# A change to a kernel

A Trainium2 kernel in raw Bass. Each change is traced through the code before it is run; then its result is given, and at the end why.

## The inputs

From the reference program:

~~~python
kernel_name = 'mk_decoder_preln_d1_seqx_r8_5ca915'
~~~

The reference program's inputs, by name, type and shape:

~~~text
x: float32 [8, 256, 128]
ctx_1024: float32 [8, 256, 128]
L0_attn_latent_queries: float32 [1, 64, 16, 8]
L0_attn_W_k: float32 [128, 128]
L0_attn_W_v: float32 [128, 128]
L0_attn_W_g: float32 [1024, 128]
L0_attn_W_p: float32 [128, 128]
L0_xattn_igate_kernel: float32 [384, 4]
L0_xattn_igate_bias: float32 [4]
L0_xattn_fgate_kernel: float32 [384, 4]
L0_xattn_fgate_bias: float32 [4]
L0_xattn_rms_scale: float32 [32]
L0_ffn_gate_w: float32 [8, 128]
L0_ffn_we_gate: float32 [8, 128, 128]
L0_ffn_we_up: float32 [8, 128, 128]
L0_ffn_we_down: float32 [8, 128, 128]
L0_ffn_ws_gate: float32 [256, 128]
L0_ffn_ws_up: float32 [256, 128]
L0_ffn_ws_down: float32 [128, 256]
~~~

## The kernel

This version passes the check below. Parts that the changes do not touch are left out, as marked.

~~~python
from contextlib import ExitStack
import numpy as np
import concourse.bass as bass
from concourse import mybir
ALU = mybir.AluOpType
ACT = mybir.ActivationFunctionType
AX_X = mybir.AxisListType.X
F32 = mybir.dt.float32
BF16 = mybir.dt.bfloat16
U32 = mybir.dt.uint32
F32R = mybir.dt.float32r
B, T, C = 8, 256, 128
P = 128
TT = T // P
NT = B * TT
H, L, D = 16, 64, 8
HP = H // 2
NH, HD = 4, 32
BH = B * NH
E, I = 8, 128
NSH = 2
CAP = 640
BLK = 4
NB = NT // BLK
WV = 2 * D + 1
VCOLS = HP * TT * WV
LN_EPS = 1e-5
RMS_EPS = 1e-6
ATTN_DVE_STEPS = 15
MIX_DVE_STEPS = 8
NEG = -1.0e30
WARM = 16
def constants():
# ... lines 34 to 39 left out
    return {
# ... lines 41 to 43 left out
        "latent_mask": np.tile(latent, (1, 8)).astype(np.float32),
        "causal_mask": np.where(i[:, None] <= i[None, :], 0.0, NEG).astype(np.float32),
        "before": (i[:, None] < i[None, :]).astype(np.float32),
        "expert_ids": np.tile(np.repeat(np.arange(E), NT)[None, :], (P, 1)).astype(np.float32),
    }
class Chain:
    def __init__(self, eng, sem):
        self.eng, self.sem, self.total, self.base, self.k = eng, sem, 0, 0, 0
    def loop(self, t, per):
        self.total += self.k
        self.base, self.per, self.k = self.total + t * per, per, 0
    def end(self, n):
        assert self.k == self.per, f"steps in the loop: {self.k}"
        self.total += n * self.per
        self.base, self.k = self.total, 0
    def count(self, ins):
        self.k += 1
        ins.then_inc(self.sem, 1)
    def wait(self):
        self.eng.wait_ge(self.sem, self.base + self.k)
    def step(self, ins):
        self.count(ins)
        self.wait()
def decoder_layer(nc, a, out):
    scale = 1.0 / float(np.sqrt(D))
    qk_scale = 1.0 / float(np.sqrt(HD))
    with ExitStack() as ctx:
        def sb(name, shape, dt=F32):
            return ctx.enter_context(nc.sbuf_tensor(name, shape, dt))
        def pb(name, shape):
            return ctx.enter_context(nc.psum_tensor(name, shape, F32))
        def sem(name):
            return ctx.enter_context(nc.semaphore(name))
# ... lines 77 to 96 left out
        before, before_b = sb("before_s", [P, P]), sb("before_b", [P, P], BF16)
# ... lines 98 to 106 left out
        ve1, ve2, ve3 = (sb(f"ve{i}", [P, TT]) for i in (1, 2, 3))
        rs1, rs2, rs3 = (sb(f"rs{i}", [P, TT]) for i in (1, 2, 3))
        nb1, nb2, nb3 = (sb(f"nb{i}", [P, TT]) for i in (1, 2, 3))
        xn1, xn2, xn3 = (sb(f"xn{i}", [P, TT, C]) for i in (1, 2, 3))
        xnT, xkT = sb("xnT", [C, T]), sb("xkT", [C, P])
        xn_hi, xn_lo = sb("xn_hi", [C, T], F32R), sb("xn_lo", [C, T], F32R)
# ... lines 113 to 151 left out
        ps3, ps4 = pb("ps3", [P, 512]), pb("ps4", [P, 512])
# ... lines 153 to 164 left out
        var1_v, var2_v, var3_v = sem("var1_v"), sem("var2_v"), sem("var3_v")
        rs1_p, rs2_p, rs3_p = sem("rs1_p"), sem("rs2_p"), sem("rs3_p")
        xn1_a, xn2_a, xn3_a = sem("xn1_a"), sem("xn2_a"), sem("xn3_a")
        kT_v, v_a, gsub_v, ssub_v, at_v, lat_v, wn_v, x1_v = (sem(n) for n in ("kT_v", "v_a", "gsub_v", "ssub_v", "at_v", "lat_v", "wn_v", "x1_v"))
        kkv_v, gt_mm, gT_a, gates_mm, gr_a, flog_a, m_v, em_a, emT_mm, emT_a, cs_v, gi_p, giT_mm, giT_a, neg_v, dif_p = (
            sem(n) for n in ("kkv_v", "gt_mm", "gT_a", "gates_mm", "gr_a", "flog_a", "m_v", "em_a", "emT_mm", "emT_a", "cs_v", "gi_p", "giT_mm", "giT_a", "neg_v", "dif_p"))
        d_mm, qk_mm, d_a, c_v, pv_mm, hs_a, ht_mm = (sem(n) for n in ("d_mm", "qk_mm", "d_a", "c_v", "pv_mm", "hs_a", "ht_mm"))
        var4_v, y_v, y2_p, x2_p, x3_mm, x3_a = (
            sem(n) for n in ("var4_v", "y_v", "y2_p", "x2_p", "x3_mm", "x3_a"))
# ... lines 174 to 192 left out
        GROUPS = (range(0, B - 2), range(B - 2, B))
# ... lines 194 to 217 left out
        def _(pool):
# ... lines 219 to 235 left out
            def scale_bias(var_ready, b, mv, ve, rs, nb, applied, done):
                pool.wait_ge(var_ready, b + 1)
                if isinstance(b, int) and b > 0:
                    pool.wait_ge(applied, b)
                own.count(pool.tensor_tensor(nb, mv[:, :, 0], minus[:], ALU.mult))
                own.step(pool.tensor_tensor(ve, mv[:, :, 1], ln_eps[:], ALU.add))
                own.step(pool.tensor_tensor(rs, ve, mhalf[:, 0:TT], ALU.pow))
                pool.tensor_tensor(nb, nb, rs, ALU.mult).then_inc(done, 1)
            mh4 = mhalf[:].rearrange("p (n h) -> p n h", n=TT)
            def low_part(b):
                pool.wait_ge(xnT_a, b + 1)
                pool.tensor_tensor(xn_lo[:], xnT[:], xn_hi[:].bitcast(F32), ALU.subtract).then_inc(xnlo_p, 1)
            def attn_step(t, front=True, nxt=True, tail=True):
                if front:
                    low_part(t + 1)
                if nxt:
                    scale_bias(var1_v, t + 2, mv1, ve1[:], rs1[:], nb1[:], xn1_a, rs1_p)
                if tail:
                    scale_bias(var2_v, t - 1, mv2, ve2[:], rs2[:], nb2[:], xn2_a, rs2_p)
            scale_bias(var1_v, 0, mv1, ve1[:], rs1[:], nb1[:], xn1_a, rs1_p)
            low_part(0)
# ... lines 257 to 270 left out
            def key_rows(i):
                pool.wait_ge(cs_v, i + 1)
                if i:
                    pool.wait_ge(giT_mm, i)
                pool.tensor_tensor(gi[:], gr[i][0:BH, :], cs[:], ALU.subtract).then_inc(gi_p, 1)
                pool.wait_ge(gi_p, i + 1)
                own.step(pool.tensor_tensor(dif[:], gi[:, P:T], gi[:, 0:P], ALU.subtract))
                own.step(pool.tensor_copy(dif3[i][0:BH, :], dif[:]))
                own.step(pool.tensor_tensor(dif_r[:], dif[:], dif3[i][0:BH, :], ALU.subtract))
            def key_low(i):
                own.step(pool.tensor_copy(dif_b[:], dif_r[:]))
                own.step(pool.tensor_copy(dif3[i][BH:2 * BH, :], dif_b[:]))
                pool.tensor_tensor(dif3[i][2 * BH:3 * BH, :], dif_r[:], dif_b[:], ALU.subtract).then_inc(dif_p, 1)
                pool.wait_ge(dif_p, i + 1)
# ... lines 285 to 288 left out
            def mix_step(t):
                b = t - 2
                if 0 <= b < B:
                    pool.wait_ge(var4_v, b + 1)
                    own.step(pool.tensor_tensor(ve4[:], v4[:], rms_eps[:], ALU.add))
                    own.step(pool.tensor_tensor(rs4[:], ve4[:], mh4, ALU.pow))
                    pool.wait_ge(y_v, b + 1)
                    pool.tensor_tensor(y2.rearrange("p n (h d) -> p (n h) d", h=NH), y1[:].rearrange("p n (h d) -> p (n h) d", h=NH),
                                       rs4[:].rearrange("p n h -> p (n h)").unsqueeze(2).to_broadcast([P, TT * NH, HD]),
                                       ALU.mult).then_inc(y2_p, 1)
                    pool.wait_ge(y2_p, b + 1)
                    pool.tensor_tensor(x[:, tiles(b), :], x[:, tiles(b), :], y2, ALU.add).then_inc(x2_p, 1)
                if 0 <= t - 3 < B:
                    scale_bias(var3_v, t - 3, mv3[(t - 3) % 2], ve3[:], rs3[:], nb3[:], xn3_a, rs3_p)
            for t in range(B + 3):
                mix_step(t)
# ... lines 305 to 308 left out
            def sum_experts(k, first, experts=E):
                for e in range(1, experts):
                    pool.wait_ge(yw_v, k * E + e + 1)
                    if e > 1:
                        pool.wait_ge(acc_p, k * (E - 1) + e - 1)
                    elif not first:
                        pool.wait_ge(fin_v, k)
                    pool.tensor_tensor(acc[:], acc[:] if e > 1 else yw[0][:], yw[e % 2][:], ALU.add).then_inc(acc_p, 1)
# ... lines 317 to 321 left out
        def _(act):
# ... lines 323 to 327 left out
            def copy_gates(b):
                act.wait_ge(gt_mm, b + 1)
                if isinstance(b, int) and b >= GROUPS[1][0]:
                    act.wait_ge(gates_mm, 1)
                act.copy(gT[:].rearrange("p n (g b h) -> p (n g) b h", g=2, b=B)[:, :, bass.ds(b, 1), :],
                         gates_ps.rearrange("p (a o h) -> p a o h", o=1, h=NH)).then_inc(gT_a, 1)
            def gate_rows(i):
                act.wait_ge(gates_mm, i + 1)
                act.wait_ge(rows_ld, 16 * len(rows_loads))
                act.activation(gr[i][:], group_rows, ACT.Identity, bias=gate_bias[:]).then_inc(gr_a, 1)
            def log_parts(i):
                f = slice(BH, 2 * BH)
                act.wait_ge(gr_a, i + 1)
                own.step(act.activation(f_abs[f, :], gr[i][f, :], ACT.Abs))
                own.step(act.activation(f_exp[f, :], f_abs[f, :], ACT.Exp, scale=-1.0))
                act.activation(f_log[f, :], f_exp[f, :], ACT.Ln, bias=1.0).then_inc(flog_a, 1)
            def exp_m(i):
                act.wait_ge(m_v, i + 1)
                if i:
                    act.wait_ge(emT_mm, i)
                act.activation(em[:], m_row[:], ACT.Exp, scale=-1.0).then_inc(em_a, 1)
            def exp_gates(b, n, first):
                act.wait_ge(gsub_v, 2 * b + n + 1)
                if not first:
                    act.wait_ge(et_mm, 2 * b + n - 1)
                act.activation(g_exp[:, n, :], g_sub[:, n, :], ACT.Exp, scale=scale).then_inc(ge_a, 1)
            def copy_xnT(b):
                act.wait_ge(xn_mm, b + 1)
                act.copy(xkT[:].rearrange("c (n t) -> c n t", n=TT), ps3[:, 0:T].rearrange("c (n t) -> c n t", n=TT)[:, :, 0:L])
                act.copy(xn_hi[:], ps3[:, 0:T])
                act.copy(xnT[:], ps3[:, 0:T]).then_inc(xnT_a, 1)
            def normalise(t, rs, nb, xn, ready, done):
                act.wait_ge(ready, t + 1)
                for n in range(TT):
                    ins = act.activation(xn[:, n, :], x[:, t * TT + n, :], ACT.Identity, bias=nb[:, n:n + 1], scale=rs[:, n:n + 1])
                ins.then_inc(done, 1)
            normalise(0, rs1, nb1, xn1, rs1_p, xn1_a)
            copy_xnT(0)
            act.wait_ge(zero_p, 1)
            def copy_qT(b):
                act.wait_ge(q_mm, b + 1)
                act.copy(qT[:, toks(b)], ps3[:, T:2 * T]).then_inc(qT_a, 1)
            def step(t, front=True, nxt=True, tail=True, q=True):
                if front:
                    act.wait_ge(kT_v, t + 1)
                    if tail:
                        act.wait_ge(at_mm, t)
                    vps = ps3[:, 2 * P:3 * P].rearrange("q (p j) -> q p j", p=HP)
                    va = vaug[:, 0:HP * TT * WV].rearrange("q (p n j) -> q p n j", p=HP, n=TT)
                    act.copy(va[0:64, :, 0, 0:2 * D], vps[0:64])
                    act.copy(va[64:128, :, 1, 0:2 * D], vps[64:128]).then_inc(v_a, 1)
                if q:
                    normalise(t - 2, rs2, nb2, xn2, rs2_p, xn2_a)
                if nxt:
                    normalise(t + 1, rs1, nb1, xn1, rs1_p, xn1_a)
                if front and not tail:
                    exp_gates(t, 0, True)
                if front:
                    act.wait_ge(ssub_v, t + 1)
                    if tail:
                        act.wait_ge(pt_mm, t)
                    act.activation(prob[:], s_sub[:], ACT.Exp, scale=scale).then_inc(p_a, 1)
                if tail:
                    act.wait_ge(wt_mm, t)
                    act.copy(wu[:].rearrange("p g t -> p (g t)"), ps4[:]).then_inc(wu_a, 1)
                if q:
                    copy_qT(t - 2)
                if front and tail:
                    exp_gates(t, 0, False)
                if q:
                    copy_gates(t - 2)
                def copy_pT():
                    act.wait_ge(pt_mm, t + 1)
                    if tail:
                        act.wait_ge(at_mm, t)
                    act.copy(pT[:], ps1[:]).then_inc(pT_a, 1)
                def copy_wnT():
                    act.wait_ge(wn_mm, t)
                    act.copy(wnT[:], ps4[:, 0:T]).then_inc(wnT_a, 1)
                def copy_eT(n, ps):
                    act.wait_ge(et_mm, 2 * t + n + 1)
                    act.copy(eT[:, :, n * P:(n + 1) * P], ps[:].rearrange("p (h t) -> p h t", h=HP)).then_inc(eT_a, 1)
                gates_first = not tail
                if nxt:
                    act.wait_ge(g_mm, 2 * t + 2)
                    copy_xnT(t + 1)
                elif front:
                    copy_pT()
                    gate_rows(0)
                    copy_wnT()
                    log_parts(0)
                    exp_gates(t, 1, False)
                if front:
                    if tail:
                        act.wait_ge(wt_mm, t)
                    if gates_first:
                        copy_eT(0, ps0)
                    if nxt:
                        copy_pT()
                    if not gates_first:
                        copy_eT(0, ps0)
                if tail and nxt:
                    copy_wnT()
                if front:
                    if nxt:
                        exp_gates(t, 1, not tail)
                    copy_eT(1, ps2)
            step(0, tail=False, q=False)
            step(1, q=False)
            with act.Fori(2, B - 1) as t:
                step(t)
            step(B - 1, nxt=False)
            def copy_xT(b):
                act.wait_ge(x3_mm, b + 1)
                act.copy(xT[:, toks(b)], ps3[:, 0:T])
                act.copy(x_hi[:, toks(b)], ps3[:, 0:T]).then_inc(x3_a, 1)
            def copy_q_last(b):
                act.wait_ge(q_mm, b + 1)
                act.copy(qT[:, toks(b)], ps3[:, T:2 * T]).then_inc(qT_a, 1)
            def decays(b, h):
                act.wait_ge(d_mm, NH * b + h + 1)
                if b:
                    act.wait_ge(c_v, NH * (b - 1) + h + 1)
                act.wait_ge(giT_a, group_of(b) + 1)
                act.activation(decay[:, h, :], halves(ps0, h)[:, 0:T + P], ACT.Exp, bias=giT[:, NH * b + h:NH * b + h + 1]).then_inc(d_a, 1)
            group_cols = lambda i: slice(NH * GROUPS[i][0], NH * GROUPS[i][-1] + NH)
            def copy_gi(i):
                act.wait_ge(giT_mm, i + 1)
                act.copy(giT[:, group_cols(i)], ps3[:, 2 * T - BH:2 * T][:, group_cols(i)]).then_inc(giT_a, 1)
            def copy_em(i):
                act.wait_ge(emT_mm, i + 1)
                act.copy(emT[:, :, group_cols(i)],
                         ps3[:, T:T + TT * BH].rearrange("p (n r) -> p n r", n=TT)[:, :, group_cols(i)]).then_inc(emT_a, 1)
            def evacuate(b):
                act.wait_ge(pv_mm, b + 1)
                if b:
                    act.wait_ge(ht_mm, b)
                act.activation(hs[:], ps3[:, 0:T], ACT.Identity, scale=rms_c[:])
                act.activation(sqT, ps3[:, 0:T], ACT.Square)
                act.copy(ss, ps3[:, T:2 * T]).then_inc(hs_a, 1)
            def mix_step(t, after=None):
                if 1 <= t <= 2:
                    copy_gates(B - 3 + t)
                if t < B:
                    decays(t, 2)
                    decays(t, 3)
                if t == 2:
                    gate_rows(1)
                if t >= 4:
                    normalise(t - 4, rs3, nb3, xn3, rs3_p, xn3_a)
                if 1 <= t <= B:
                    evacuate(t - 1)
                if t == 2:
                    log_parts(1)
                if t + 1 < B:
                    decays(t + 1, 0)
                    decays(t + 1, 1)
                if after:
                    after()
                if t == 1:
                    copy_q_last(B - 1)
                if t == 4:
                    exp_m(1)
                if t >= 4:
                    copy_xT(t - 4)
                if t == 4:
                    copy_gi(1)
                    copy_em(1)
            exp_m(0)
            copy_gi(0)
            decays(0, 0)
            decays(0, 1)
            act.wait_ge(wt_mm, B)
            act.copy(wu[:].rearrange("p g t -> p (g t)"), ps4[:]).then_inc(wu_a, 1)
            decays(0, 2)
            decays(0, 3)
            normalise(B - 2, rs2, nb2, xn2, rs2_p, xn2_a)
            act.wait_ge(wn_mm, B)
            act.copy(wnT[:], ps4[:, 0:T]).then_inc(wnT_a, 1)
            copy_em(0)
            decays(1, 0)
            decays(1, 1)
            copy_q_last(B - 2)
            normalise(B - 1, rs2, nb2, xn2, rs2_p, xn2_a)
            def silu(n, par):
                act.wait_ge(gu_mm, n + 1)
                if not (isinstance(n, int) and n < 2):
                    act.wait_ge(hh_v, n - 1)
                act.activation(si[par][:], halves(ps0, par), ACT.Silu).then_inc(si_a, 1)
            for t in range(1, B - 1):
                mix_step(t)
            mix_step(B - 1, after=lambda: silu(0, 0))
            mix_step(B, after=lambda: silu(1, 1))
            normalise(B - 3, rs3, nb3, xn3, rs3_p, xn3_a)
            silu(2, 0)
            copy_xT(B - 3)
            silu(3, 1)
            silu(4, 0)
            normalise(B - 2, rs3, nb3, xn3, rs3_p, xn3_a)
            copy_xT(B - 2)
            normalise(B - 1, rs3, nb3, xn3, rs3_p, xn3_a)
            silu(5, 1)
            copy_xT(B - 1)
            act.wait_ge(lsub_v, 1)
            act.activation(lexp, lsub, ACT.Exp).then_inc(lexp_a, 1)
            for n in range(6, NSH * NB):
                silu(n, n % 2)
            with act.Fori(0, NB) as k:
                for e in range(E):
                    silu(routed(k, e), e % 2)
        @block.vector
        def _(dve):
            own = Chain(dve, dve_own)
            tt = dve.tensor_tensor
            def stats(b, bn):
                for n in range(TT):
                    own.count(dve.bn_stats(bn[:, n, :], x[:, b * TT + n, :]))
            def moments(bn, mv, done):
                for n in range(TT):
                    ins = dve.bn_aggr(mv[:, n, :], bn[:, n, :])
                    if n < TT - 1:
                        own.count(ins)
                ins.then_inc(done, 1)
            dve.wait_ge(x0_ld, 16)
            stats(0, bn1)
            own.wait()
            moments(bn1, mv1, var1_v)
            for j in range(2):
                half = slice(512 * j, 512 * j + 512)
                if j == 0:
                    dve.wait_ge(wg_ld, 16)
                dve.tensor_copy(wg_hi[:, half], wg[:, half]).then_inc(wghi_v, 1)
            for j in range(2):
                half = slice(512 * j, 512 * j + 512)
                dve.wait_ge(wghi_v, j + 1)
                tt(wg_lo[:, half], wg[:, half], wg_hi[:, half].bitcast(F32), ALU.subtract).then_inc(wglo_v, 1)
            dve.wait_ge(ident_ld, 16)
            own.step(dve.tensor_copy(ident_b[:], ident[:]))
            eye = ident[:].rearrange("p (h l) -> p h l", h=2)
            own.step(tt(rep_b[:].rearrange("p (h l) -> p h l", h=2), eye[:, 0:1, :].to_broadcast([P, 2, L]),
                        eye[:, 1:2, :].to_broadcast([P, 2, L]), ALU.add))
            dve.wait_ge(mask_ld, 16 * len(mask_loads))
            own.step(dve.tensor_copy(latent_mask_b[:], latent_mask[:]))
            own.step(dve.tensor_copy(causal_b[:], causal[:]))
            own.step(dve.tensor_copy(before_b[:], before[:]))
            dve.tensor_copy(pick_h[:], ident[:].rearrange("p (h d) -> p h d", h=NH)[:, :, 0]).then_inc(const_v, 1)
            dve.tensor_reduce(ones_h[:], ident[:].rearrange("p (h d) -> p h d", h=NH), AX_X, ALU.add).then_inc(const_v, 1)
            for part in range(3):
                dve.tensor_copy(pick[BH * part:BH * part + BH], ident[0:BH, 0:BH]).then_inc(const_v, 1)
            def subtract_max(ps, n_groups, mx, dst, ready, count, used, used_count, done):
                dve.wait_ge(ready, count)
                if used is not None:
                    dve.wait_ge(used, used_count)
                v = ps[:].rearrange("p (g l) -> p g l", g=n_groups)
                own.step(dve.tensor_reduce(mx, v, AX_X, ALU.max))
                tt(dst.rearrange("p (g l) -> p g l", g=n_groups), v, mx.unsqueeze(2).to_broadcast([P, n_groups, L]),
                   ALU.subtract).then_inc(done, 1)
            def keys(b, nxt=True):
                if nxt:
                    stats(b + 1, bn1)
                dve.wait_ge(kv_mm, b + 1)
                if not (isinstance(b, int) and b == 0):
                    dve.wait_ge(s_mm, b)
                own.step(tt(k1[:], ps3[:, 0:P], cos[:], ALU.mult))
                own.step(tt(k2[:], ps3[:, P:2 * P], sin[:], ALU.mult))
                tt(kT[:], k1[:], k2[:], ALU.add).then_inc(kT_v, 1)
                if nxt:
                    moments(bn1, mv1, var1_v)
            def weights(t):
                dve.wait_ge(wtr_mm, t)
                w = ps4[:].rearrange("p (g j) -> p g j", j=32)
                own.step(dve.reciprocal(w_rden[:].rearrange("p (g h) -> p g h", h=2), w[:, :, 2 * D:2 * D + 2]))
                tt(wn[:].rearrange("p n (g h d) -> p (n g) h d", h=2, d=D),
                   w[:, :, 0:2 * D].rearrange("p g (h d) -> p g h d", h=2),
                   w_rden[:].rearrange("p (g h) -> p g h", h=2).unsqueeze(3).to_broadcast([P, TT * HP, 2, D]),
                   ALU.mult).then_inc(wn_v, 1)
            def attn_residual(t):
                dve.wait_ge(pr_mm, t)
                tt(x[:, tiles(t - 1), :], x[:, tiles(t - 1), :], ps4[:, 0:T].rearrange("p (n c) -> p n c", n=TT),
                   ALU.add).then_inc(x1_v, 1)
                dve.wait_ge(x1_v, t)
            def step(t, front=True, nxt=2, tail=True, rows=None):
                first = not tail
                if front:
                    if first:
                        subtract_max(ps0, H, g_max[:, 0, :], g_sub[:, 0, :], g_mm, 2 * t + 1,
                                     None if first else ge_a, 2 * t - 1, gsub_v)
                    subtract_max(ps1, 16, s_max[:], s_sub[:], s_mm, t + 1, None if first else p_a, t, ssub_v)
                    if not first:
                        subtract_max(ps0, H, g_max[:, 0, :], g_sub[:, 0, :], g_mm, 2 * t + 1,
                                     None if first else ge_a, 2 * t - 1, gsub_v)
                if tail:
                    weights(t)
                if front:
                    subtract_max(ps2, H, g_max[:, 1, :], g_sub[:, 1, :], g_mm, 2 * t + 2,
                                 None if first else ge_a, 2 * t, gsub_v)
                if nxt:
                    keys(t + 1, nxt=nxt == 2)
                if front:
                    dve.wait_ge(at_mm, t + 1)
                    av = ps1[:].rearrange("q (p w) -> q p w", p=HP)
                    den = av[:, :, 0:TT * WV].rearrange("q p (n j) -> q p n j", n=TT)[:, :, :, 2 * D]
                    own.step(dve.reciprocal(a_rden[:], den))
                    for h2 in range(2):
                        r = slice(64 * h2, 64 * h2 + 64)
                        chunks = av[r, :, 0:TT * WV].rearrange("q p (n j) -> q p n j", n=TT)
                        ins = tt(a_n[r], chunks[:, :, :, D * h2:D * h2 + D], a_rden[r].unsqueeze(3).to_broadcast([64, HP, TT, D]), ALU.mult)
                        if h2 < 1:
                            own.count(ins)
                    ins.then_inc(at_v, 1)
                if tail and not rows:
                    attn_residual(t)
                if front:
                    own.wait()
# ... lines 642 to 644 left out
                    own.count(tt(lat[0:64, :, 0:D], a_n[0:64, :, 0, :], a_n[0:64, :, 1, :], ALU.add))
                if tail and not rows:
                    stats(t - 1, bn2)
                    own.wait()
# ... lines 649 to 658 left out
            def scan_rows(i):
                dve.wait_ge(flog_a, i + 1)
                own.step(dve.scalar_tensor_tensor(out=logf[:], in0=gr[i][f, :], scalar=0.0, in1=f_log[f, :],
                                                  op0=ALU.min, op1=ALU.subtract))
                if i:
                    dve.wait_ge(gi_p, i)
                dve.tensor_tensor_scan(cs[:], logf[:], zeros[:], 0.0, ALU.add, ALU.add).then_inc(cs_v, 1)
                if i:
                    dve.wait_ge(em_a, i)
                dve.tensor_tensor_scan(m_row[:], logf[:], gr[i][0:BH, :], -3.0e38, ALU.add, ALU.max).then_inc(m_v, 1)
            def neg_rows(i):
                dve.wait_ge(m_v, i + 1)
                own.step(tt(neg[:], cs[:], m_row[:], ALU.subtract))
                own.step(dve.tensor_copy(neg3[i][0:BH, 0:T], neg[:]))
                own.step(tt(neg_r[:], neg[:], neg3[i][0:BH, 0:T], ALU.subtract))
            def neg_low(i):
                own.step(dve.tensor_copy(neg3[i][BH:2 * BH, 0:T], neg_r[:]))
                own.step(tt(neg3[i][2 * BH:3 * BH, 0:T], neg_r[:], neg3[i][BH:2 * BH, 0:T], ALU.subtract))
                dve.tensor_copy(neg3[i][:, T:T + P], neg3[i][:, P:T]).then_inc(neg_v, 1)
# ... lines 678 to 694 left out
            def low_part(b):
                dve.wait_ge(x3_a, b + 1)
                tt(x_lo[:, toks(b)], xT[:, toks(b)], x_hi[:, toks(b)].bitcast(F32), ALU.subtract).then_inc(xlo_v, 1)
            def weigh(b, h):
                dve.wait_ge(qk_mm, b + 1)
                dve.wait_ge(d_a, NH * b + h + 1)
                if b > 1 and h == 0:
                    dve.wait_ge(pv_mm, b - 1)
                dve.scalar_tensor_tensor(out=cc[b % 2][:, h, :], in0=score_bank(h)[:, 0:T + P], scalar=qk_scale,
                                         in1=decay[:, h, :], op0=ALU.mult, op1=ALU.mult).then_inc(c_v, 1)
# ... lines 705 to 719 left out
            def mixed_moments(b):
                dve.wait_ge(x2_p, b + 1)
                stats(b, bn3)
                own.wait()
                if b > 1:
                    dve.wait_ge(rs3_p, b - 1)
                moments(bn3, mv3[b % 2], var3_v)
            def mix_step(t):
                if t < B:
                    for h in range(NH):
                        weigh(t, h)
                if t >= 5:
                    low_part(t - 5)
                if 1 <= t <= B:
                    normaliser(t - 1)
                if t >= 2:
                    mixed_moments(t - 2)
                if t == 2:
                    scan_rows(1)
                if t == 3:
                    neg_rows(1)
                if t == 4:
                    neg_low(1)
# ... lines 743 to 755 left out
            def hidden(n, slot):
                dve.wait_ge(si_a, n + 1)
                if not (isinstance(n, int) and n < 4):
                    dve.wait_ge(dn_mm, n - 3)
                tt(hh[slot], halves(ps1, slot), si[slot % 2], ALU.mult).then_inc(hh_v, 1)
            def add_shared(k):
                dve.wait_ge(dn_mm, NSH * (k + 1))
                dve.wait_ge(xn3_a, min(B, (k + 1) * BLK // TT))
                xb = x[:, k * BLK:(k + 1) * BLK, :]
                tt(xb, xb, halves(ps2, 1).rearrange("p (n c) -> p n c", n=BLK), ALU.add).then_inc(sx_v, 1)
# ... lines 766 to 819 left out
            def places():
                dve.wait_ge(cnt_mm, 1)
                flat = lambda v: v.rearrange("p e n -> p (e n)")
                own.step(dve.tensor_copy(flat(tot), ps4[:, 3 * P:4 * P]))
                own.step(dve.tensor_tensor_scan(flat(pre), flat(carry[:]), flat(tot), 0.0, ALU.mult, ALU.add))
                own.step(tt(flat(pre), flat(pre), flat(tot), ALU.subtract))
                own.step(tt(flat(pos), ps4[:, 2 * P:3 * P], flat(pre), ALU.add))
                dve.scalar_tensor_tensor(out=comb, in0=pos, scalar=float(CAP), in1=ow,
                                         op0=ALU.is_lt, op1=ALU.mult).then_inc(comb_v, 1)
                dve.wait_ge(sx_v, NB)
                dve.wait_ge(comb_v, 1)
            def weighted(k, e, first=False):
                dve.wait_ge(dn_mm, routed(k, e) + 1)
                if not first or e >= 2:
                    dve.wait_ge(acc_p, k * (E - 1) + max(e - 2, 1) if e >= 2 else k * (E - 1))
                tt(yw[e % 2], halves(ps2, e).rearrange("p (n c) -> p n c", n=BLK),
                   comb[:, e, bass.ds(k * BLK, BLK)].unsqueeze(2).to_broadcast([P, BLK, C]), ALU.mult).then_inc(yw_v, 1)
            def finish(k):
                xb = x[:, bass.ds(k * BLK, BLK), :]
                dve.wait_ge(acc_p, (k + 1) * (E - 1))
                tt(xb, xb, acc, ALU.add).then_inc(fin_v, 1)
            def experts(k, first):
                for e in range(0, E, 2):
                    if e or not first:
                        hidden(routed(k, e), e % 4)
                        hidden(routed(k, e + 1), e % 4 + 1)
# ... lines 846 to 850 left out
                    if e:
                        weighted(k, e - 2, first)
                        weighted(k, e - 1, first)
                    elif not first:
                        weighted(k - 1, E - 2)
                        weighted(k - 1, E - 1)
# ... lines 857 to 869 left out
        def _(pe):
            mm = pe.matmul
            def gates_of(b):
                pe.wait_ge(rows_ld, 16 * len(rows_loads))
                pe.wait_ge(kkv_v, 1)
                pe.wait_ge(qT_a, b + 1)
                for n in range(TT):
                    cols = bass.ds(b * T + n * P, P)
                    out_n = gates_ps[:, 2 * NH * n:2 * NH * n + 2 * NH].rearrange("p (g h) -> p g h", g=2)
                    mm(out_n, ctxT[:, cols], gate_cols(kk), start=True, stop=False)
                    ins = mm(out_n, qT[:, cols], gate_cols(kq), start=False, stop=True)
                ins.then_inc(gt_mm, 1)
            def gate_rows(i):
                pe.wait_ge(gT_a, GROUPS[i][-1] + 2)
                for n in range(TT):
                    ins = pe.transpose(ps3[0:2 * BH, n * P:n * P + P], gT[:, n, :], ident[:])
                ins.then_inc(gates_mm, 1)
            def transpose_em(i):
                pe.wait_ge(em_a, i + 1)
                for n in range(TT):
                    ins = pe.transpose(ps3[:, T + n * BH:T + (n + 1) * BH], em[:, n * P:(n + 1) * P], ident[0:BH, 0:BH])
                ins.then_inc(emT_mm, 1)
            def transpose_gi(i):
                pe.wait_ge(gi_p, i + 1)
                pe.transpose(ps3[:, 2 * T - BH:2 * T], gi[:, 0:P], ident[0:BH, 0:BH]).then_inc(giT_mm, 1)
            def transpose_xn(b):
                pe.wait_ge(xn1_a, b + 1)
                for n in range(TT):
                    ins = pe.transpose(ps3[:, n * P:(n + 1) * P], xn1[:, n, :], ident[:])
                ins.then_inc(xn_mm, 1)
# ... lines 900 to 905 left out
            def keys_values(b):
                pe.wait_ge(xnT_a, b + 1)
                mm(ps3[:, 0:P], wk[:], xkT[:], start=True, stop=True)
                mm(ps3[:, P:2 * P], wkr[:], xkT[:], start=True, stop=True)
                mm(ps3[:, 2 * P:3 * P], xkT[:], wv[:], start=True, stop=True).then_inc(kv_mm, 1)
            keys_values(0)
            pe.wait_ge(wglo_v, 2)
            def heads(t, later):
                pe.wait_ge(eT_a, 2 * t)
                pe.wait_ge(lat_v, t)
                if later:
                    pe.wait_ge(x1_v, t - 1)
                for p in range(HP):
                    r = 32 * (p % 4)
                    ins = mm(ps4[r:r + 32, T * (p // 4):T * (p // 4) + T], lat[:, p, :], eT[:, p, :],
                             start=True, stop=True)
                ins.then_inc(wt_mm, 1)
            def transpose_heads(t):
                pe.wait_ge(wu_a, t)
                for n in range(TT):
                    for g in range(2):
                        ins = pe.transpose(ps4[:, (2 * n + g) * P:(2 * n + g + 1) * P], wu[:, g, n * P:(n + 1) * P], ident[:])
                ins.then_inc(wtr_mm, 1)
            def transpose_wn(t):
                pe.wait_ge(wn_v, t)
                for n in range(TT):
                    ins = pe.transpose(ps4[:, n * P:(n + 1) * P], wn[:, n, :], ident[:])
                ins.then_inc(wn_mm, 1)
            def project(t):
                pe.wait_ge(wnT_a, t)
                for n in range(TT):
                    ins = mm(ps4[:, n * P:(n + 1) * P], wnT[:, n * P:(n + 1) * P], wp[:], start=True, stop=True)
                ins.then_inc(pr_mm, 1)
            def transpose_xn2(b):
                pe.wait_ge(xn2_a, b + 1)
                pe.wait_ge(gT_a, b + 1)
                for n in range(TT):
                    ins = pe.transpose(ps3[:, T + n * P:T + n * P + P], xn2[:, n, :], ident[:])
                ins.then_inc(q_mm, 1)
            def step(t, front=True, nxt=True, tail=True, q=True):
                first = not tail
                def gates(n, ps):
                    if not first:
                        pe.wait_ge(eT_a, 2 * t - 1 + n)
                    for j in range(2):
                        for i, (xp, wp_) in enumerate(((xn_hi, wg_hi), (xn_hi, wg_lo), (xn_lo, wg_hi))):
                            ins = mm(ps[:, 512 * j:512 * j + 512], xp[:, n * P:(n + 1) * P], wp_[:, 512 * j:512 * j + 512],
                                     start=(i == 0), stop=(i == 2))
                    ins.then_inc(g_mm, 1)
                if front and first:
                    pe.wait_ge(xnlo_p, t + 1)
                    gates(0, ps0)
                if front:
                    pe.wait_ge(kT_v, t + 1)
                    if first:
                        pe.wait_ge(const_v, 5)
                        pe.wait_ge(zero_p, 1)
                        pe.wait_ge(attn_ld, 16 * len(attn_loads))
                    if not first:
                        pe.wait_ge(at_v, t)
                    sides = [(ps1[:, 512 * i:512 * i + 512], slice(64 * i, 64 * i + 64)) for i in range(2)]
# ... lines 967 to 972 left out
                    ins.then_inc(s_mm, 1)
                if front and not first:
                    pe.wait_ge(xnlo_p, t + 1)
                    gates(0, ps0)
                if tail:
                    heads(t, q)
                if q:
                    pe.wait_ge(v_a, t + 1)
                    transpose_xn2(t - 2)
                if front:
                    gates(1, ps2)
                if tail:
                    transpose_heads(t)
                if q and not nxt:
                    gates_of(t - 2)
                if nxt:
                    if q:
                        pe.wait_ge(qT_a, t - 1)
                    else:
                        pe.wait_ge(v_a, t + 1)
                    transpose_xn(t + 1)
                if q and nxt:
                    gates_of(t - 2)
                def transpose_gates(n, ps):
                    pe.wait_ge(ge_a, 2 * t + n + 1)
                    for p in range(HP):
                        ins = pe.transpose(ps[:, p * P:(p + 1) * P], g_exp[:, n, p * P:(p + 1) * P], ident[:])
                    ins.then_inc(et_mm, 1)
                gates_first = first
                if front:
                    if gates_first:
                        transpose_gates(0, ps0)
                    pe.wait_ge(p_a, t + 1)
                    for p in range(HP):
                        ins = pe.transpose(ps1[:, p * P:(p + 1) * P], prob[:, p * P:(p + 1) * P], ident[:])
                    ins.then_inc(pt_mm, 1)
                    if not nxt:
                        gate_rows(0)
                    if not gates_first:
                        transpose_gates(0, ps0)
                if tail:
                    transpose_wn(t)
                if nxt:
                    keys_values(t + 1)
                if front:
                    pe.wait_ge(pT_a, t + 1)
                    for p in range(HP):
                        w = p * TT * WV
                        ins = mm(ps1[:, p * P:p * P + TT * WV], pT[:, p * P:(p + 1) * P], vaug[:, w:w + TT * WV], start=True, stop=True)
                    ins.then_inc(at_mm, 1)
                if tail:
                    project(t)
                if front:
                    transpose_gates(1, ps2)
            step(0, tail=False, q=False)
            step(1, q=False)
            for t in range(2, B - 1):
                step(t)
            step(B - 1, nxt=False)
            def decay_logs(b, h):
                if b or h > 1:
                    pe.wait_ge(d_a, NH * b + h - 1)
                g, r, d = group_of(b), pick[:, NH * b + h:NH * b + h + 1].to_broadcast([3 * BH, P]), halves(ps0, h)
                if b == GROUPS[g][0] and h == 0:
                    pe.wait_ge(neg_v, g + 1)
                    pe.wait_ge(dif_p, g + 1)
                mm(d[:, 0:T + P], r, neg3[g][:], start=True, stop=True)
                mm(d[:, T:T + P], dif3[g][:], r, start=False, stop=True, skip_group_check=True)
                corners = d[:, 0:T + P].rearrange("p (n t) -> p n t", t=P)[:, 0:TT + 1:TT, :]
                mm(corners, ident_b[:], causal_b[:].unsqueeze(1).to_broadcast([P, TT, P]), start=False, stop=True,
                   skip_group_check=True).then_inc(d_mm, 1)
            def scores(b):
                if b:
                    pe.wait_ge(c_v, NH * b)
                for n in range(TT):
                    for h in range(NH):
                        rows = slice(HD * h, HD * h + HD)
                        cols = slice(0, T) if n == 0 else slice(T, T + P)
                        ins = mm(score_bank(h)[:, cols], ctxT[rows, b * T + n * P:b * T + n * P + P], qT[rows, b * T + n * P:(b + 1) * T],
                                 start=(n == 0), stop=True, skip_group_check=True)
                ins.then_inc(qk_mm, 1)
            def weigh_values(b):
                pe.wait_ge(c_v, NH * (b + 1))
                if b == 0:
                    pe.wait_ge(val_ld, 16)
                    pe.wait_ge(gT_a, B)
                elif b == 1:
                    pe.wait_ge(gr_a, 2)
                elif b == 4:
                    pe.wait_ge(emT_a, 2)
                elif b > 4:
                    pe.wait_ge(x3_a, b - 3)
                for src, col in ((vall, 0), (None, T)):
                    for n in range(TT):
                        for h in range(NH):
                            rows = slice(HD * h, HD * h + HD)
                            w = ones_f[:] if src is None else src[:, b * TT + n, rows]
                            m_ = cc[b % 2][:, h, 0:T] if n == 0 else cc[b % 2][:, h, T:T + P]
                            ins = mm(ps3[rows, col + n * P:col + T], w, m_, start=(n == 0 and col == 0), stop=True, skip_group_check=True)
                ins.then_inc(pv_mm, 1)
            def transpose_mixed(b):
                pe.wait_ge(hs_a, b + 1)
                if b == 0:
                    pe.wait_ge(x1_v, B)
                else:
                    pe.wait_ge(y_v, b)
                if b >= 4:
                    pe.wait_ge(x3_a, b - 3)
                    logits(b - 4)
                for n in range(TT):
                    pe.transpose(ps4[:, n * P:(n + 1) * P], hs[:, n * P:(n + 1) * P], ident[:])
                for i, (src, sel) in enumerate(((ss, pick_h), (sqT, ones_h))):
                    for n in range(TT):
                        o = T + (i * TT + n) * NH
                        ins = mm(ps4[:, o:o + NH], src[:, n * P:(n + 1) * P], sel[:], start=True, stop=True, skip_group_check=True)
                ins.then_inc(ht_mm, 1)
            def logits(b):
                if b == 0:
                    pe.wait_ge(exp_ld, 16 * len(exp_loads))
                for n in range(b * TT, b * TT + TT):
                    ins = mm(ps4[:, 3 * P + n * E:3 * P + n * E + E], xT[:, n * P:(n + 1) * P], gate_w[:, 0:E],
                             start=True, stop=True, skip_group_check=True)
                return ins
            def transpose_xn3(b):
                pe.wait_ge(xn3_a, b + 1)
                pe.wait_ge(hs_a, min(B, b + 4))
                if b:
                    pe.wait_ge(x3_a, b)
                for n in range(TT):
                    ins = pe.transpose(ps3[:, n * P:(n + 1) * P], xn3[:, n, :], ident[:])
                ins.then_inc(x3_mm, 1)
            def mix_step(t, after=None):
                if t < B:
                    scores(t)
                    if 1 <= t <= 2:
                        gates_of(B - 3 + t)
                    decay_logs(t, 2)
                    decay_logs(t, 3)
                if t == 2:
                    gate_rows(1)
                    decay_logs(t + 1, 0)
                    decay_logs(t + 1, 1)
                if 1 <= t <= B:
                    weigh_values(t - 1)
                if t != 2 and t + 1 < B:
                    decay_logs(t + 1, 0)
                    decay_logs(t + 1, 1)
                if after:
                    after()
                if 1 <= t <= B:
                    transpose_mixed(t - 1)
                if t == 1:
                    transpose_xn2(B - 1)
                if t == 4:
                    transpose_gi(1)
                    transpose_em(1)
                if t >= 4:
                    transpose_xn3(t - 4)
            transpose_gi(0)
            pe.wait_ge(eT_a, 2 * B - 1)
            decay_logs(0, 0)
            decay_logs(0, 1)
            heads(B, True)
            pe.wait_ge(at_v, B)
            pe.wait_ge(eT_a, 2 * B)
            scores(0)
            pe.wait_ge(giT_a, 1)
            transpose_em(0)
            transpose_heads(B)
            decay_logs(0, 2)
            decay_logs(0, 3)
            transpose_wn(B)
            decay_logs(1, 0)
            decay_logs(1, 1)
            project(B)
            pe.wait_ge(emT_a, 1)
            transpose_xn2(B - 2)
            for t in range(1, B - 1):
                mix_step(t)
            def up(n, e, k):
                par = e % 2
                if not (isinstance(n, int) and n < 2):
                    pe.wait_ge(si_a, n - 1)
                    pe.wait_ge(hh_v, n - 1)
                xh, xl = (v[:, bass.ds(k * BLK * P, BLK * P)] for v in (x_hi, x_lo))
                for ps, (hi, lo) in zip((ps0, ps1), we_parts):
                    for i, (w, cols) in enumerate(((hi, xh), (hi, xl), (lo, xh))):
                        ins = mm(halves(ps, par), w[:, e, :], cols, start=(i == 0), stop=(i == 2))
                ins.then_inc(gu_mm, 1)
            def down(n, e, slot, ps, add=False):
                pe.wait_ge(hh_v, n + 1)
                for m in range(BLK):
                    ins = mm(ps[:, m * P:(m + 1) * P], hh[slot][:, m * P:(m + 1) * P], we_d[:, e, :],
                             start=(m == 0 and not add), stop=True, skip_group_check=True)
                ins.then_inc(dn_mm, 1)
            def shared_down(k, js=range(NSH)):
                if k and js[0] == 0:
                    pe.wait_ge(sx_v, k)
                for j in js:
                    down(NSH * k + j, E + j, (NSH * k + j) % 4, halves(ps2, 1), add=j > 0)
            pe.wait_ge(exp_ld, 16 * len(exp_loads))
            pe.wait_ge(we_p, 2)
            def first_up():
                pe.wait_ge(xlo_v, BLK // TT)
                pe.wait_ge(c_v, NH * B - 3)
                pe.wait_ge(d_a, NH * B - 1)
                up(0, E, 0)
            def second_up():
                pe.wait_ge(d_a, NH * B)
                up(1, E + 1, 0)
            mix_step(B - 1, after=first_up)
            mix_step(B, after=second_up)
            pe.wait_ge(xlo_v, 2 * BLK // TT)
            up(2, E, 1)
            shared_down(0)
            transpose_xn3(B - 3)
            pe.wait_ge(y_v, B)
            logits(B - 4)
            up(3, E + 1, 1)
            pe.wait_ge(xlo_v, 3 * BLK // TT)
            up(4, E, 2)
            shared_down(1)
            transpose_xn3(B - 2)
            logits(B - 3)
            up(5, E + 1, 2)
            transpose_xn3(B - 1)
            logits(B - 2)
            shared_down(2, [0])
            pe.wait_ge(x3_a, B)
            logits(B - 1).then_inc(lg_mm, 1)
            pe.wait_ge(xlo_v, B)
            up(6, E, 3)
            shared_down(2, [1])
            up(7, E + 1, 3)
            up(routed(0, 0), 0, 0)
            shared_down(NB - 1)
            def count_before():
                pe.wait_ge(ohb_v, 1)
                ohf = ohb[:].rearrange("p e n -> p (e n)")
                mm(ps4[:, 2 * P:3 * P], before_b[:], ohf, start=True, stop=True)
                mm(ps4[:, 3 * P:4 * P], ones_b[:], ohf, start=True, stop=True).then_inc(cnt_mm, 1)
            def routed_down(k, e, first=False):
                if not first or e >= 2:
                    pe.wait_ge(yw_v, k * E + e - 1)
                elif e == 1:
                    pe.wait_ge(sx_v, NB)
                down(routed(k, e), e, e % 4, halves(ps2, e))
            def experts(k, first):
                for e in range(0, E, 2):
                    if e or not first:
                        up(routed(k, e), e, k)
                    up(routed(k, e + 1), e + 1, k)
                    if first and e == 2:
                        count_before()
                    if e:
                        routed_down(k, e - 2, first)
                        routed_down(k, e - 1, first)
                    elif not first:
                        routed_down(k - 1, E - 2)
                        routed_down(k - 1, E - 1)
            experts(0, True)
            with pe.Fori(1, NB) as k:
                experts(k, False)
            routed_down(NB - 1, E - 2)
            routed_down(NB - 1, E - 1)
def kernel(x, ctx_1024, L0_attn_latent_queries, L0_attn_W_k, L0_attn_W_v, L0_attn_W_g, L0_attn_W_p,
           L0_xattn_igate_kernel, L0_xattn_igate_bias, L0_xattn_fgate_kernel, L0_xattn_fgate_bias,
           L0_xattn_rms_scale, L0_ffn_gate_w, L0_ffn_we_gate, L0_ffn_we_up, L0_ffn_we_down,
           L0_ffn_ws_gate, L0_ffn_ws_up, L0_ffn_ws_down):
    import concourse.bacc as bacc
    from concourse.bass_utils import run_bass_kernel_spmd
    con = np.ascontiguousarray
    latents = np.asarray(L0_attn_latent_queries)[0]
    qblk = np.zeros((H, D, HP, 2, L), np.float32)
    for h in range(H):
        qblk[h, :, h // 2, h % 2, :] = latents[:, h, :].T
    wkT = np.asarray(L0_attn_W_k).T
    swap = np.arange(C) ^ 1
    ik, fk = np.asarray(L0_xattn_igate_kernel), np.asarray(L0_xattn_fgate_kernel)
    def gate_kernel(part):
        g = np.zeros((C, B, 2, B, NH), np.float32)
        for b in range(B):
            g[:, b, 0, b, :] = ik[part * C:(part + 1) * C]
            g[:, b, 1, b, :] = fk[part * C:(part + 1) * C]
        return g.reshape(C, B, 2 * BH)
    gate_w = np.zeros((C, 96), np.float32)
    gate_w[:, 0:E] = np.asarray(L0_ffn_gate_w).T
    def experts(routed, shared, down):
        r, s = np.asarray(routed), np.asarray(shared)
        s = s.reshape(C, NSH, I).transpose(1, 0, 2) if down else s.reshape(NSH, I, C)
        return con(np.concatenate([r, s]).transpose(2, 0, 1))
    arrays = {
# ... lines 1265 to 1269 left out
        "gate_bias": con(np.concatenate([np.tile(L0_xattn_igate_bias, B), np.tile(L0_xattn_fgate_bias, B)])[:, None]),
        "rms": con(np.broadcast_to(np.tile(L0_xattn_rms_scale, NH), (P, TT, C))),
# ... lines 1272 to 1278 left out
    ins = {n: nc.dram_tensor(f"in_{n}", v.shape, mybir.dt.from_np(v.dtype), kind="ExternalInput").ap() for n, v in arrays.items()}
    out = nc.dram_tensor("out", (B, T, C), F32, kind="ExternalOutput").ap()
# ... lines 1281 to 1284 left out
~~~

## The check

Each version is built for the chip and then run in the instruction-level simulator with its race detector on. The run must end, and the outputs must be finite and agree with the reference within bounds. A version can fail by a data race, a semaphore race, a deadlock, NaN or inf, wrong values, a read of memory that it has not written, or a refusal by the build. The simulator fills memory that was never written with NaN and refuses most reads of bytes that still belong to an earlier tile.

## Change 1, to the kernel above

~~~diff
--- before.py
+++ after.py
@@ -468,31 +468,35 @@
             def mix_step(t, after=None):
                 if 1 <= t <= 2:
                     copy_gates(B - 3 + t)
+                if t == 1:
+                    normalise(B - 1, rs2, nb2, xn2, rs2_p, xn2_a)
+                if t >= 3:
+                    evacuate(t - 1)
                 if t < B:
                     decays(t, 2)
                     decays(t, 3)
                 if t == 2:
                     gate_rows(1)
-                if t >= 4:
-                    normalise(t - 4, rs3, nb3, xn3, rs3_p, xn3_a)
-                if 1 <= t <= B:
+                if t < 3:
                     evacuate(t - 1)
                 if t == 2:
                     log_parts(1)
-                if t + 1 < B:
-                    decays(t + 1, 0)
-                    decays(t + 1, 1)
-                if after:
-                    after()
-                if t == 1:
-                    copy_q_last(B - 1)
-                if t == 4:
-                    exp_m(1)
                 if t >= 4:
                     copy_xT(t - 4)
                 if t == 4:
                     copy_gi(1)
                     copy_em(1)
+                if t + 1 < B:
+                    decays(t + 1, 0)
+                    decays(t + 1, 1)
+                if 3 <= t < B:
+                    normalise(t - 3, rs3, nb3, xn3, rs3_p, xn3_a)
+                if after:
+                    after()
+                if t == 1:
+                    copy_q_last(B - 1)
+                if t == 3:
+                    exp_m(1)
             exp_m(0)
             copy_gi(0)
             decays(0, 0)
@@ -508,7 +512,6 @@
             decays(1, 0)
             decays(1, 1)
             copy_q_last(B - 2)
-            normalise(B - 1, rs2, nb2, xn2, rs2_p, xn2_a)
             def silu(n, par):
                 act.wait_ge(gu_mm, n + 1)
                 if not (isinstance(n, int) and n < 2):
@@ -1102,32 +1105,37 @@
                     ins = pe.transpose(ps3[:, n * P:(n + 1) * P], xn3[:, n, :], ident[:])
                 ins.then_inc(x3_mm, 1)
             def mix_step(t, after=None):
+                if t >= 3:
+                    weigh_values(t - 1)
                 if t < B:
                     scores(t)
-                    if 1 <= t <= 2:
+                    if t < 3:
                         gates_of(B - 3 + t)
                     decay_logs(t, 2)
                     decay_logs(t, 3)
                 if t == 2:
                     gate_rows(1)
                     decay_logs(t + 1, 0)
+                if t < 3:
+                    weigh_values(t - 1)
+                    if t == 1:
+                        decay_logs(t + 1, 0)
                     decay_logs(t + 1, 1)
-                if 1 <= t <= B:
-                    weigh_values(t - 1)
-                if t != 2 and t + 1 < B:
-                    decay_logs(t + 1, 0)
-                    decay_logs(t + 1, 1)
-                if after:
-                    after()
-                if 1 <= t <= B:
-                    transpose_mixed(t - 1)
-                if t == 1:
-                    transpose_xn2(B - 1)
                 if t == 4:
                     transpose_gi(1)
                     transpose_em(1)
                 if t >= 4:
                     transpose_xn3(t - 4)
+                if t < 3 or not after:
+                    transpose_mixed(t - 1)
+                if 3 <= t < B - 1:
+                    decay_logs(t + 1, 0)
+                    decay_logs(t + 1, 1)
+                if after:
+                    after()
+                    transpose_mixed(t - 1)
+                if t == 1:
+                    transpose_xn2(B - 1)
             transpose_gi(0)
             pe.wait_ge(eT_a, 2 * B - 1)
             decay_logs(0, 0)
~~~

### Trace

1. The diff by hunk.
 - ACT `mix_step`: `normalise(B - 1, rs2, ...)` moves into t=1. `evacuate(t - 1)` goes first for t>=3 (reads `ps3`, increments `hs_a`). `copy_xT`, `copy_gi(1)`, `copy_em(1)` move ahead of the next decays. The `rs3` normalise becomes t-3, for 3<=t<B. `exp_m(1)` moves to t=3.
 - ACT prologue: the old `normalise(B - 1, ...)` call goes.
 - PE `mix_step`: `weigh_values(t - 1)` (writes `ps3`, `pv_mm`) goes first for t>=3. `gates_of` is guarded by `t < 3`. The `decay_logs` of t+1 are resequenced. `transpose_gi(1)`, `transpose_em(1)` and `transpose_xn3(t - 4)` (all write `ps3`) now precede `transpose_mixed(t - 1)`. `transpose_mixed` sits after `after()` for t=7, 8.

2. ACT t=1. Does `normalise(7, rs2...)` after `copy_gates(6)` starve anything? `copy_gates(6)` waits `gt_mm >= 7`, raised by PE `gates_of(6)`, which needs `qT_a >= 7`, raised by `copy_q_last(6)` in the prologue. Nothing there needs `xn2` of batch 7. Its consumer, `transpose_xn2(B - 1)`, is last in PE t=1 and waits `xn1`'s sibling `xn2_a >= 8`. ACT reaches that without it. `gT_a` counts in the passing code show one increment outside the printed copies (`gate_rows(0)` waits 7 when batches 0..5 give 6), so `weigh_values(0)`'s wait of 8 is met after `copy_gates(6)`. Closed.

3. PE t=1 and t=2, `decay_logs`. At t=1: `weigh_values(0)`, then (2,0) waits `d_a >= 7`, (2,1) waits 8. ACT does `decays(1,2)`, `decays(1,3)` before `evacuate(0)`, reaching 8. At t=2: (3,0) waits 11, then `weigh_values(1)` waits `gr_a >= 2` and `c_v >= 8`, then (3,1) waits 12. ACT order is `decays(2,2)`, `decays(2,3)`, `gate_rows(1)`, `evacuate(1)`. `gate_rows(1)` on PE precedes `weigh_values(1)`. No cycle.

4. t=3. PE `weigh_values(2)` waits `c_v >= 12`, from DVE t=2, fed by `d_a` 12 of ACT t=2. It overwrites `ps3` after `evacuate(1)`: `transpose_mixed(1)` at the end of PE t=2 waited `hs_a >= 2`. ACT `evacuate(2)` then waits `pv_mm >= 3` and `ht_mm >= 2`, both issued earlier on PE. `normalise(0, rs3...)` waits `rs3_p >= 1`: Pool t=3 needs `var3_v` 1 from DVE t=2, and its own b=1 part, from DVE's t=2 normaliser and `ht_mm` 2. `exp_m(1)` needs `m_v >= 2` from DVE t=2 (`scan_rows(1)`) and `emT_mm >= 1`. All reachable; `em_a` becomes 2 at ACT t=3.

5. t=4 on PE, in order:
 - `weigh_values(3)`: waits `c_v >= 16`, writes all of `ps3`, columns 0:512, and raises `pv_mm` to 4.
 - `scores(4)`: `pe.wait_ge(c_v, NH * b)`, 16.
 - `decay_logs(4,2)` and `(4,3)`: `d_a >= 17` and 18.
 - `transpose_gi(1)`: `pe.wait_ge(gi_p, i + 1)`, 2, then writes `ps3[:, 2 * T - BH:2 * T]`, columns 480:512.
 - `transpose_em(1)`: `em_a >= 2`, writes `ps3` columns 256:320.
 - `transpose_xn3(0)`: `hs_a >= 4`.
 - `transpose_mixed(3)`: `hs_a >= 4`.
 ACT t=4 begins with `evacuate(3)`, which waits `pv_mm >= 4`, and `act.copy(ss, ps3[:, T:2 * T]).then_inc(hs_a, 1)` reads columns 256:512.

6. Question: does anything hold `transpose_gi(1)` until `evacuate(3)` has read `ps3`? Before the change `transpose_mixed(3)` stood ahead of it with `pe.wait_ge(hs_a, b + 1)`, 4. That wait now comes after. The remaining candidates:
 - `d_a` 17 and 18 come from `decays(4,0)` and `decays(4,1)`, which ACT runs at the end of t=3, before `evacuate(3)`.
 - `c_v` 16 comes from DVE `weigh(3, 3)`, which needs `d_a` 16, from ACT t=3.
 - `em_a` 2 comes from `exp_m(1)`, also moved into ACT t=3.
 - `gi_p` 2 comes from `key_rows(1)`, which waits `cs_v >= 2` (DVE t=2) and `giT_mm >= 1`.
 None carries `evacuate(3)`. PE order alone does not help: the reader is on ACT, and the Trainium skill's overview says engines run in parallel and meet only at semaphores.

7. Could Pool's place for `key_rows(1)` supply the order? Its call is among left-out lines. After Pool `mix_step(4)` or earlier, Pool has waited at most `var4_v >= 3` and `y_v >= 3`, for batch 2, whose data comes from `evacuate(2)`, so `hs_a` 3. `var3_v` up to 2 is older still. After Pool `mix_step(5)` it would have waited `var4_v >= 4`, batch 3, whose normaliser (partly left out) plausibly needs `ht_mm` 4 from `transpose_mixed(3)`, now behind `transpose_gi(1)` on PE: that placement would be a cycle rather than an order. DVE runs `neg_rows(1)` at t=3 and `neg_low(1)` at t=4, so the earlier Pool place is more likely, though not shown.

8. Consequence of the open pair. `transpose_gi(1)` and `transpose_em(1)` write `ps3` columns 480:512 and 256:320 while the three reads of `evacuate(3)` run or have yet to run. `ps3` is [P, 512] fp32, one 2 KiB bank. The PSUM page of the Trainium skill says a TensorE write and a ScalarE read of the same bank and quadrant collide even at disjoint columns, and need a semaphore. Columns here also overlap with `ss`, so late reads would take transposed gates instead of normaliser sums.

9. Remaining `ps3` order. `transpose_xn3(0)` keeps `hs_a >= 4`. ACT `copy_xT(0)`, then `copy_gi(1)`, `copy_em(1)`; the next `ps3` writer, `weigh_values(4)`, waits `emT_a >= 2`, last of these. `weigh_values(5)` waits `x3_a >= 2`, and `transpose_xn3(1)` waits `hs_a >= 5`. From t=5 on each `ps3` write is guarded.

10. `xn3` reuse: `normalise(1, rs3...)` at ACT t=4 follows `copy_xT(0)`, which waited `x3_mm >= 1`, so PE has read batch 0. At t=7 `normalise(4)` follows `copy_xT(3)`. At t=8 none runs inside, then `normalise(B - 3)` is 5: each batch occurs once.

11. Ends. t=7: `first_up` waits `xlo_v` 2 (DVE t=6), `c_v` 29 and `d_a` 31; ACT does `decays(7,2)` before `copy_xT(3)`, `normalise(4)` and `silu(0, 0)`. Pool's `rs3_p` 5 needs `ht_mm` 6, from PE t=6. `transpose_mixed(6)` after `first_up` holds none of these. t=8: `weigh_values(7)` waits `x3_a >= 4`, raised by `copy_xT(3)`, and `transpose_xn3(4)` waits `hs_a >= 8` from `evacuate(7)`, first on ACT at t=8. No further fault.

12. Weighing: the one break is at t=4, where the `hs_a >= 4` wait slid behind `transpose_gi(1)` and `transpose_em(1)`. With the likely Pool placement this leaves two unordered accesses to bank `ps3`, on PE and ACT, which a race detector should report before any output is compared. A hang is the lesser possibility, if Pool issues `key_rows(1)` late. Forecast: a data race on `ps3`.

Verdict before the run: it fails with a data race (chance of passing: 6 in 100).

### Result

The version failed with a data race.

~~~text
PsumBankConflict: PSUM bank conflict (core 0): PE WRITE(ps3) and the earlier Activation READ(ps3) both use PSUM bank 6, partitions 0-31, and nothing orders them: the earlier instruction is Activation instruction #199 and engine PE is only synchronized with Activation instructions through #193.
Prior Instruction I-887 : ACT TensorCopy out=[dt.float32@wu_set+256:[[512, 128], [1, 256]]] in=[dt.float32@ps3_set+256:[[512, 128], [1, 256]]]  update:S[hs_a]++1
Current Instruction I-3124 :  PE Matmult wait:S[gi_p]>=2 out=[dt.float32@ps3_set+480:[[512, 128], [1, 32]]] in=[dt.float32@ident_s_set:[[128, 32], [1, 32]], dt.float32@gi_set:[[256, 32], [1, 128]]] start_tensor_calc=True stop_tensor_calc=True is_transpose=True tile_size=(32, 128) tile_position=(0, 0)  update:S[giT_mm]++1
~~~

## Trying a fix

Step 6 found it: `transpose_gi(1)` (columns 480:512, `gi_p` wait 2) races the `ss` copy of `evacuate(3)`, Activation #199, while PE is ordered only through #193. The moved call needs `hs_a` at 4 before it; that wait also covers `transpose_em(1)`.

~~~diff
--- before.py
+++ after.py
@@ -1123,4 +1123,5 @@
                     decay_logs(t + 1, 1)
                 if t == 4:
+                    pe.wait_ge(hs_a, t)
                     transpose_gi(1)
                     transpose_em(1)
~~~

At t=4 the wait asks for `hs_a` 4, which the third read of `evacuate(3)` raises. That read needs `pv_mm` 4 and `ht_mm` 3, both issued earlier on PE, so no cycle arises, and `transpose_xn3(0)` asks for the same count anyway. Later writers of `ps3` have `emT_a`, `x3_a` and `hs_a` waits. The remaining risk is another race or a cycle through left-out Pool and DVE lines; a pass is likely. Chance of passing: 87 in 100.

The patched version passed the check.

The run confirms that no race or hang is left in the simulator; the patched version was not run on a chip. The patch cures the fault. It gives up the overlap of `transpose_gi(1)` with the reads of `evacuate(3)`, and keeps both transposes ahead of `transpose_mixed(3)`. Moving the two transposes back below that call, and `transpose_xn3(0)` behind them, would also mend it, but would undo part of the change. No run tested the wait for `transpose_em(1)` alone.

## Why change 1 failed

The deciding rule is the one on the PSUM page of the Trainium skill: guard PSUM by bank and quadrant with a semaphore. In the passing kernel the `hs_a` wait in `transpose_mixed(3)` stood ahead of both transposes. By that page a chip would be harmed where the accesses meet: `PSUM_COLLISION` and wrong reads. A write that lands first would also replace columns still to be read.

The trace in hindsight. Steps 5 and 6 decided the case, and both hold. Step 7 rested on left-out lines for where Pool calls `key_rows(1)`. The message settles that the wait on `gi_p` brought no order after the read, and the run ended in a conflict, not in the hang that step 12 held possible. Step 2 inferred a `gT_a` increment that is not printed. Steps 2, 3, 4, 9, 10 and 11 closed the other moves, and the patched version passed, so the simulator found no second fault there. For `transpose_em(1)` the race of step 8 follows from the code, but the message does not name it; the same added wait stands before it.

To carry over. When a block is moved down an engine's queue, list the semaphore waits inside it and check each instruction that now runs ahead of them. For a PSUM write, find the wait that orders it after the last access, read or write, that another engine makes to the same bank and quadrants.
